# A change to a kernel

A Trainium2 kernel in Tile for eight cores. Each change is traced through the code before it is run; then its result is given, and at the end why.

## The inputs

From the reference program:

~~~python
kernel_name = 'mk_seq_preln_d1_jaxref_r8_710799'
~~~

The reference program's inputs, by name, type and shape, before any split over the cores:

~~~text
L0_attn_hidden_states: bfloat16 [8, 256, 128]
L0_attn_Wq: bfloat16 [128, 128]
L0_attn_Wk: bfloat16 [128, 128]
L0_attn_Wv: bfloat16 [128, 128]
L0_attn_Wb: bfloat16 [4, 128]
L0_attn_qconv_w: bfloat16 [128, 4]
L0_attn_kconv_w: bfloat16 [128, 4]
L0_attn_vconv_w: bfloat16 [128, 4]
L0_attn_fir_short_w: bfloat16 [4, 32, 3]
L0_attn_fir_long_w: bfloat16 [4, 32, 63]
L0_attn_gate_w1: bfloat16 [256, 160]
L0_attn_gate_b1: bfloat16 [256]
L0_attn_gate_w2: bfloat16 [16, 256]
L0_attn_log_temp: bfloat16 [4]
L0_attn_base_bias: bfloat16 [4, 4]
L0_attn_floor_raw: bfloat16 [4, 4]
L0_attn_onorm_w: bfloat16 [32]
L0_attn_Wo: bfloat16 [128, 128]
L0_ffn_Wg: bfloat16 [128, 8]
L0_ffn_W11: bfloat16 [8, 128, 256]
L0_ffn_W12: bfloat16 [8, 128, 256]
L0_ffn_W2: bfloat16 [8, 256, 128]
~~~

## The kernel

This version passes the check below. Parts that the changes do not touch are left out, as marked.

~~~python
import numpy as np
import ml_dtypes
import concourse.bass as bass
import concourse.tile as tile
from concourse import mybir
from concourse.libnrt import PhysicalAddress, get_dma_mask_from_physical, logical_to_physical_core_id
BF = mybir.dt.bfloat16
F32 = mybir.dt.float32
ALU = mybir.AluOpType
AF = mybir.ActivationFunctionType
AX = mybir.AxisListType
EPS_LN = 1e-5
def input_shard_spec():
    return {"L0_attn_hidden_states": (("core_a", "core_b", "hbm"), None, None)}
def _consts():
    p = np.arange(128)[:, None]
    f = np.arange(128)[None, :]
    same = (p // 32) == (f // 32)
    cols = {}
    parts = []
    off = 0
    def add(name, a):
        nonlocal off
        full = np.zeros((128, a.shape[1]), np.float32)
        full[: a.shape[0]] = a
        cols[name] = (off, a.shape[0], a.shape[1])
        parts.append(full)
        off += a.shape[1]
    hs = ((p // 32) == np.arange(4)[None, :]).astype(np.float32)
    i32 = np.arange(32)[None, :]
    add("ident", (p == f).astype(np.float32))
    add("hsel", hs)
    add("negL", -(i32 < (p % 32)).astype(np.float32))
    add("r32", (i32 == (p % 32)).astype(np.float32))
    add("bd", same.astype(np.float32))
    add("maskP", ((p % 32) <= i32).astype(np.float32))
    add("negI", -(p == f).astype(np.float32))
    add("cent", (p == f) - same / 32.0)
    add("hsel32", hs / 32.0)
    add("cen128", (p == f) - np.full((128, 128), 1 / 128.0))
    add("avg", np.full((128, 128), 1 / 128.0))
    for pi in (3, 1, 0):
        for s in range(2):
            m = np.zeros((128, 32), np.float32)
            for h in range(4):
                m[h * 32:(h + 1) * 32, 8 * pi + 2 * h + s] = 1 / 32.0
            add(f"sel{pi}{s}", m)
    add("rep32", (np.arange(32)[:, None] == (f % 32)).astype(np.float32))
    add("ones", np.ones((1, 128), np.float32))
    return np.concatenate(parts, 1), cols
WARM = 6
SEQ = (
# ... lines 53 to 55 left out
HOW = "vpvvvpva"
def kernel(tc, ins, outs):
    nc = tc.nc
    g = {k.replace("L0_attn_", "a_").replace("L0_ffn_", "f_"): v[tuple(slice(None) for _ in v.shape)] for k, v in ins.items()}
    carr, ccols = _consts()
    ctab = nc.inline_tensor(carr.astype(ml_dtypes.bfloat16), name="ctab")
    CW = carr.shape[1]
    CA = 196
    V, S, P, T = nc.vector, nc.scalar, nc.gpsimd, nc.tensor
    LNEXP = "natural_log_exp_and_others"
    with tc.sbuf_pool(name="sb", bufs=1) as sb:
        ob = sb.tile([128, 2, 128], BF, name="ob")
        every = sb.tile([128, 7, 256], BF, name="every")
# ... lines 69 to 89 left out
def _body(tc, nc, g, ctab, ccols, CW, CA, V, S, P, T, LNEXP, sb, ob):
    with tc.psum_pool(name="ps", bufs=1) as pp:
        def ps(shape, dt=F32):
            return pp.tile(shape, dt, name="ps", tag="ps", bufs=8)
        late = _attn(tc, nc, g, ctab, ccols, CW, CA, V, S, P, T, LNEXP, sb, ps)
        _tail(tc, nc, g, ctab, ccols, CW, CA, V, S, P, T, LNEXP, sb, ps, ob, late)
def _attn(tc, nc, g, ctab, ccols, CW, CA, V, S, P, T, LNEXP, sb, ps):
    def st(shape, dt, name, **k):
        return sb.tile(shape, dt, name=name, **k)
    def mm(out, lhsT, rhs, start=True, stop=True):
        T.matmul(out, lhsT, rhs, start=start, stop=stop, skip_group_check=True)
    xt = st([128, 2, 128], BF, "xt")
    ct = st([128, CW], BF, "ct")
    W3 = st([128, 3, 128], BF, "W3")
    cw = st([128, 3, 4], BF, "cw")
    wb = st([4, 128], BF, "wb")
    fw = st([128, 68], BF, "fw")
    P.memset(fw[:, 0:65:64], 0.0)
    gw1 = st([128, 2, 160], BF, "gw1")
    gw2 = st([16, 256], BF, "gw2")
    b1b = st([128, 2], BF, "b1b")
    row = st([1, 36], BF, "row")
    selp = st([128, 6, 128], BF, "selp")
    P.memset(selp[:, :, 32:128], 0.0)
    onw = st([32, 1], BF, "onw")
    wo = st([128, 128], BF, "wo")
    xp = st([128, 2, 128], BF, "xp")
    wg = st([128, 8], BF, "wg")
    w11 = st([128, 8, 256], BF, "w11")
    w12 = st([128, 8, 256], BF, "w12")
    w2 = st([128, 8, 2, 128], BF, "w2")
    S.dma_start(cw[:, 0, :], g["a_kconv_w"][:, :])
    S.dma_start(row[:, 0:4], g["a_log_temp"].unsqueeze(0))
    D = nc.sync.dma_start
    D(xt[:], g["a_hidden_states"][0].rearrange("(t p) d -> p t d", p=128))
# ... lines 125 to 128 left out
    D(wb[:], g["a_Wb"][:, :])
    D(cw[:, 2, :], g["a_qconv_w"][:, :])
    D(W3[:, 2, :], g["a_Wq"][:, :])
    D(fw[:, 1:64], g["a_fir_long_w"].rearrange("h d k -> (h d) k"))
    D(fw[:, 65:68], g["a_fir_short_w"].rearrange("h d k -> (h d) k"))
    D(ct[:, CA:CW], ctab[:, CA:CW])
    so = ccols["sel30"][0]
    D(selp[:, :, 0:32], ctab[:, so:so + 192].rearrange("p (a b) -> p a b", a=6))
    D(row[:, 4:20], g["a_floor_raw"].rearrange("h p -> (h p)").unsqueeze(0))
    D(row[:, 20:36], g["a_base_bias"].rearrange("h p -> (h p)").unsqueeze(0))
    D(gw1[:], g["a_gate_w1"].rearrange("(a p) c -> p a c", p=128))
    D(gw2[:], g["a_gate_w2"][:, :])
    D(b1b[:], g["a_gate_b1"].rearrange("(a p) -> p a", p=128))
    D(onw[:], g["a_onorm_w"].unsqueeze(1))
    D(wo[:], g["a_Wo"][:, :])
    D(xp[:], g["a_hidden_states"][0].rearrange("(p t) d -> p t d", t=2))
    D(wg[:], g["f_Wg"][:, :])
    D(w11[:], g["f_W11"].rearrange("e h i -> h e i"))
    D(w12[:], g["f_W12"].rearrange("e h i -> h e i"))
    D(w2[:], g["f_W2"].rearrange("e (a p) h -> p e a h", p=128))
    def C(name):
        o, rows, w = ccols[name]
        return ct[0:rows, o:o + w]
    ident = C("ident")
    warm = st([128, 512], BF, "warm")
    V.memset(warm[:], 0.0)
# ... lines 155 to 157 left out
    P.memset(epsc[:, 0:1], EPS_LN)
    P.memset(epsc[:, 1:2], 1e-6)
    xnT = st([128, 3 + 256], BF, "xnT")
    PB = st([128, 4, 318], BF, "PB")
    vpad = PB[:, 3, :]
    vT = PB[:, 3, 62:318]
    P.memset(xnT[:, 0:3], 0.0)
    P.memset(PB[:, 3, 0:62], 0.0)
    km = st([128, 8, 128], BF, "km")
    PTx = st([128, 4, 2, 128], BF, "PTx")
    V.memset(km[:], 0.0)
    V.memset(PTx[:], 0.0)
    S.preload_act_table_set(LNEXP)
    wps = ps([128, 512])
    for i in range(WARM):
# ... lines 173 to 182 left out
    S.activation(rs[:], mv[:, :, 1], AF.Ln, bias=epsc[:, 0:1])
    V.scalar_tensor_tensor(ga[:, 0:4], row[:, 0:4], -1.0, row[:, 0:4], ALU.mult, ALU.max)
    S.activation(rs[:], rs[:], AF.Exp, scale=-0.5)
    S.activation(ga[:, 0:4], ga[:, 0:4], AF.Exp, scale=-1.0)
    xn = st([128, 2, 128], BF, "xn")
    for t in range(2):
        V.tensor_scalar(xn[:, t, :], xt[:, t, :], mv[:, t, 0:1], rs[:, t:t + 1], ALU.subtract, ALU.mult)
    dgs, wps3 = [], []
    def wtap_mm(j):
        wp = ps([128, 4, 128])
        mm(wp[:], W3[:, j, :], dgs[j][:])
        wps3.append(wp)
    def diag(j):
        dg = st([128, 4, 128], BF, f"dg{j}")
        P.affine_select(dg[:], cw[:, j, :].unsqueeze(2).to_broadcast([128, 4, 128]),
                        [[0, 4], [1, 128]], ALU.is_equal, 0.0, base=0, channel_multiplier=-1)
        dgs.append(dg)
    M17 = st([128, 32, 17], BF, "M17")
    diag(0)
    diag(1)
    diag(2)
    P.tensor_copy(M17[:], C("r32").unsqueeze(2).to_broadcast([128, 32, 17]))
    w1s = st([128, 256], BF, "w1s")
    P.memset(w1s[:], 0.0)
    nh = st([128, 8], F32, "nh")
    P.memset(nh[:], -0.5)
    Vs = st([128, 4, 316], BF, "Vs")
    P.memset(Vs[:, :, 0:60], 0.0)
    FW = st([128, 4, 17], BF, "FW")
    Wd = st([128, 4, 32, 17], BF, "Wd")
    wt = [st([128, 4, 128], BF, f"wt{j}") for j in range(3)]
    def warmers(n, N=512):
        wps = ps([128, 512])
        for _ in range(n):
            mm(wps[:, 0:N], warm[:, 0:128], warm[:, 0:N])
    wtap_mm(0)
    warmers(1)
    S.copy(wt[0][:], wps3[0][:])
    S.activation(ga[:, 0:4], ga[:, 0:4], AF.Ln, bias=1.0)
    S.preload_act_table_set("silu_and_others")
    tp = ps([128, 2, 128], BF)
    for t in range(2):
        T.transpose(tp[:, t, :], xn[:, t, :], ident)
    V.tensor_copy(xnT[:, 3:259], tp[:].rearrange("p t d -> p (t d)"))
    V.scalar_tensor_tensor(gr[:, 0:4], row[:, 0:4], 0.0, ga[:, 0:4], ALU.max, ALU.add)
    V.tensor_scalar(gr[:, 0:4], gr[:, 0:4], 1e-4, None, ALU.add)
    V.reciprocal(gr[:, 0:4], gr[:, 0:4])
    wbp = ps([128, 4], BF)
    wbT = st([128, 4], BF, "wbT")
    flp = []
    def fwt():
        FWp = ps([128, 4, 17])
        for s in range(4):
            for h in range(4):
                mm(FWp[32 * s:32 * s + 32, h, :], ident[:, 32 * h:32 * h + 32], fw[:, s:s + 65:4], start=(h == 0))
        S.copy(FW[:], FWp[:])
    def fwd(h, E):
        E.tensor_tensor(Wd[:, h], FW[:, h, :].unsqueeze(1).to_broadcast([128, 32, 17]), M17[:], ALU.mult)
    def vsh(x):
        vp = ps([128, 2, 256])
        for hh in range(2):
            h = 2 * x + hh
            for s in range(4):
                mm(vp[32 * s:32 * s + 32, hh, :], ident[:, 32 * h:32 * h + 32], vpad[:, 59 + s:315 + s], start=(hh == 0))
        vsp.append(vp)
    def vsh_ev(x):
        S.copy(Vs[:, 2 * x:2 * x + 2, 60:316], vsp[x][:])
    vsp = []
    firq = list(range(17))
    def fill(n):
        if not flp:
            flp.append(ps([128, 2, 256]))
        fl = flp[0]
        for _ in range(n):
            if not firq:
                return
            m = firq.pop(0)
            for h in range(4):
                hs = slice(32 * h, 32 * h + 32)
                if m < 16:
                    mm(fl[hs, 1, :], Wd[:, h, :, m], Vs[:, h, 4 * m:4 * m + 256], start=(m == 0))
                else:
                    mm(fl[hs, 0, :], Wd[:, h, :, m], Vs[:, h, 60:316], start=False)
    kT = st([128, 256], BF, "kT")
    qT = st([128, 256], BF, "qT")
    cps = []
    def conv(j):
        cp = ps([128, 256])
        for t in range(4):
            mm(cp[:], wt[j][:, t, :], xnT[:, t:t + 256], start=(t == 0), stop=(t == 3))
        cps.append(cp)
    conv(0)
    S.activation(kT[:], cps[0][:], AF.Silu)
    T.transpose(wbp[:], wb[:], ident[0:4, 0:4])
    V.tensor_copy(wbT[:], wbp[:])
    wtap_mm(1)
    S.copy(wt[1][:], wps3[1][:])
    wtap_mm(2)
    small = ps([128, 2, 2, 4])
    for t in range(2):
        mm(small[:, 0, t, :], xnT[:, 3 + 128 * t:131 + 128 * t], wbT[:], start=(t == 0))
    k2 = st([128, 256], BF, "k2")
    V.tensor_mul(k2[:], kT[:], kT[:])
    beta = st([128, 8], F32, "beta")
    S.activation(beta[:], small[:, 0].rearrange("p a b -> p (a b)"), AF.Tanh, scale=0.5)
    S.copy(wt[2][:], wps3[2][:])
    def gram(rhs):
        G = [ps([128, 2, 32]) for _ in range(4)]
        for t in range(2):
            for c in range(4):
                for h in range(4):
                    hs, cs = slice(32 * h, 32 * h + 32), slice(128 * t + 32 * c, 128 * t + 32 * c + 32)
                    mm(G[h][32 * c:32 * c + 32, t, :], kT[hs, cs], rhs[hs, cs])
        return G
    GQ = gram(kT)
    skp = ps([128, 2, 4])
    for t in range(2):
        mm(skp[:, t, :], k2[:, 128 * t:128 * t + 128], C("hsel"))
    ktp = ps([128, 2, 128], BF)
    for t in range(2):
        T.transpose(ktp[:, t, :], kT[:, 128 * t:128 * t + 128], ident)
    conv(1)
    S.activation(vT, cps[1][:], AF.Silu)
    A1 = st([128, 4, 2, 32], F32, "A1")
    nL = C("negL").unsqueeze(1).to_broadcast([128, 2, 32])
    V.tensor_tensor(A1[:, 0], GQ[0][:], nL, ALU.mult)
    V.tensor_tensor(A1[:, 1], GQ[1][:], nL, ALU.mult)
    ske = st([128, 8], F32, "ske")
    V.tensor_scalar(ske[:], skp[:].rearrange("p a b -> p (a b)"), 1e-6, None, ALU.add)
    rk = st([128, 8], F32, "rk")
    P.tensor_tensor(rk[:], ske[:], nh[:], ALU.pow)
    V.tensor_tensor(A1[:, 2], GQ[2][:], nL, ALU.mult)
    dd = st([128, 8], F32, "dd")
    V.reciprocal(dd[:], ske[:])
    V.tensor_tensor(A1[:, 3], GQ[3][:], nL, ALU.mult)
    V.tensor_scalar(beta[:], beta[:], 1.0, 0.5, ALU.add, ALU.mult)
    V.tensor_mul(dd[:], dd[:], beta[:])
    fwt()
    conv(2)
    S.activation(qT[:], cps[2][:], AF.Silu)
    S.activation(gr[:, 4:20], row[:, 4:20], AF.Tanh, scale=0.5)
    vtp = ps([128, 2, 128], BF)
    for t in range(2):
        T.transpose(vtp[:, t, :], vT[:, 128 * t:128 * t + 128], ident)
    X = st([128, 4, 2, 96], BF, "X", tag="X", bufs=2)
    AT = st([128, 4, 2, 32], BF, "AT", tag="AT", bufs=2)
    ddb = dd[:].rearrange("p (t h) -> p h t", t=2).unsqueeze(3).to_broadcast([128, 4, 2, 32])
    rkb = rk[:].rearrange("p (t h) -> p h t", t=2).unsqueeze(3).to_broadcast([128, 4, 2, 32])
    V.tensor_tensor(X[:, :, :, 0:32], A1[:], ddb, ALU.mult)
    V.transpose(AT[:], X[:, :, :, 0:32])
    V.tensor_tensor(X[:, :, :, 64:96], ktp[:].rearrange("p t (h d) -> p h t d", h=4), ddb, ALU.mult)
    kt = st([128, 2, 128], BF, "kt")
    q2 = st([128, 256], BF, "q2")
    P.tensor_scalar(gr[:, 4:20], gr[:, 4:20], 1.0, 0.025, ALU.add, ALU.mult)
    V.tensor_mul(rk[:], rk[:], beta[:])
    V.tensor_copy(kt[:], ktp[:])
    V.tensor_tensor(X[:, :, :, 32:64], vtp[:].rearrange("p t (h d) -> p h t d", h=4), rkb, ALU.mult)
    V.tensor_mul(q2[:], qT[:], qT[:])
    fwd(0, P)
    fwd(1, P)
    W = _gate_weights(tc, C, S, V, P, T, mm, ps, st, ident, gw1, gw2, b1b, row, onw, wo, xt, one1, gr, w1s, wg)
    W["mm"](0)
    PQ = gram(qT)
    PT = st([128, 4, 2, 32], BF, "PT")
    for h in range(4):
        S.copy(PT[:, h], PQ[h][:])
    P.tensor_tensor(PT[:].rearrange("p h t d -> p (h t) d"), PT[:].rearrange("p h t d -> p (h t) d"),
                    C("maskP").unsqueeze(1).to_broadcast([128, 8, 32]), ALU.mult)
    for c in range(4):
        q = slice(32 * c, 32 * c + 32)
        P.tensor_copy(PTx[q, :, :, q], PT[q])
    W["ev"](0)
    fwd(2, V)
    rq = st([128, 256], F32, "rq")
    sqe = st([128, 8], F32, "sqe")
    rqh = st([128, 2, 8], BF, "rqh")
    P4 = st([128, 2, 128, 4], BF, "P4")
    prods = st([128, 4, 4, 256], BF, "prods")
    paths = [PB[:, i, 62:318] for i in range(4)]
    mps = []
    for it in range(5):
        lo = 0 if it < 4 else 32
        SQ = []
        for x in range(2):
            sqt = ps([128, 2, 2, 96])
            hs = slice(2 * x, 2 * x + 2)
            for c in range(4):
                q = slice(32 * c, 32 * c + 32)
                mm(sqt[q, :, :, 32:96], ident[q, q], X[q, hs, :, 32:96], start=True, stop=False)
            for hh in range(2):
                for t in range(2):
                    for c in range(4):
                        q = slice(32 * c, 32 * c + 32)
                        mm(sqt[q, hh, t, lo:96], AT[q, 2 * x + hh, t, :], X[q, 2 * x + hh, t, lo:96], start=False)
            SQ.append(sqt)
            if x == 1 and it < 2:
                vsh(it)
            if x == 0 and it in (2, 4):
                fill(3)
            elif x == 0 and it == 3:
                for i in range(2):
                    mps.append(ps([128, 4, 128]))
                    mm(mps[i][:], ident, C("negI").unsqueeze(1).to_broadcast([128, 4, 128]), start=True, stop=False)
        Xn = st([128, 4, 2, 96], BF, "X", tag="X", bufs=2)
        if it < 4:
            ATn = st([128, 4, 2, 32], BF, "AT", tag="AT", bufs=2)
            S.copy(Xn[:, 0:2, :, 0:32], SQ[0][:, :, :, 0:32])
            S.copy(Xn[:, 0:2, :, 32:96], SQ[0][:, :, :, 32:96])
            V.transpose(ATn[:, 0:2], Xn[:, 0:2, :, 0:32])
            V.tensor_copy(Xn[:, 2:4, :, 0:32], SQ[1][:, :, :, 0:32])
            V.transpose(ATn[:, 2:4], Xn[:, 2:4, :, 0:32])
            if it < 2:
                vsh_ev(it)
            elif it == 2:
                W["ev"](1)
            S.copy(Xn[:, 2:4, :, 32:96], SQ[1][:, :, :, 32:96])
            q = slice(32 * it, 32 * it + 32)
            V.tensor_copy(km[q, it:8:4, :], kt[q, :, :])
            if it == 1:
                fwd(3, V)
            AT = ATn
        else:
            V.tensor_copy(Xn[:, 0:2, :, 32:96], SQ[0][:, :, :, 32:96])
            S.copy(Xn[:, 2:4, :, 32:96], SQ[1][:, :, :, 32:96])
            fill(5)
            S.copy(P4[:, :, :, 3], vtp[:])
        X = Xn
        if it == 0:
            sq = ps([128, 2, 4])
            for t in range(2):
                mm(sq[:, t, :], q2[:, 128 * t:128 * t + 128], C("hsel"))
            V.tensor_scalar(sqe[:], sq[:].rearrange("p a b -> p (a b)"), 1e-6, None, ALU.add)
            P.tensor_tensor(sqe[:], sqe[:], nh[:], ALU.pow)
            P.tensor_copy(rqh[:, 0, :], sqe[:])
            P.tensor_tensor(rqh[:, 1, :], sqe[:], rqh[:, 0, :], ALU.subtract)
            W["norms"]()
            W["rep"]()
        elif it == 1:
            W["mm"](1)
            P.tensor_mul(prods[:, 3, 3, :], paths[3], paths[3])
    MT = st([128, 8, 128], BF, "MT")
    Bp = ps([128, 8, 32])
    def U(h, t):
        return X[:, h, t, 32:64]
    def Wk(h, t):
        return X[:, h, t, 64:96]
    def bmm(c):
        for h in range(4):
            mm(Bp[32 * h:32 * h + 32, c, :], km[:, c, 32 * h:32 * h + 32], U(h, c // 4), start=(c == 0), stop=False)
    bmm(0)
    for t in range(2):
        for h in range(4):
            mm(mps[t][32 * h:32 * h + 32, :, 32 * h:32 * h + 32], Wk(h, t), km[:, 4 * t:4 * t + 4, 32 * h:32 * h + 32], start=False, stop=True)
        for c in range(max(1, 4 * t), min(4 * t + 4, 7)):
            bmm(c)
    fill(3)
    rqp = ps([128, 256])
    Sc = st([128, 8, 32], BF, "Sc")
    V.tensor_copy(Sc[:, 1, :], Bp[:, 0, :])
    S.mul(MT[:, 1, :], mps[0][:, 1, :], -1.0)
    S.mul(MT[:, 2:4, :], mps[0][:, 2:4, :], -1.0)
    S.mul(MT[:, 4:7, :], mps[1][:, 0:3, :], -1.0)
    SBD = st([128, 8, 128], BF, "SBD")
    Qn = st([128, 256], BF, "Qn")
    def sbd(c):
        V.tensor_tensor(SBD[:, c, :].rearrange("p (h d) -> p h d", h=4), Sc[:, c, :].unsqueeze(1).to_broadcast([128, 4, 32]),
                        C("bd").rearrange("p (h d) -> p h d", h=4), ALU.mult)
    def intra(O, part):
        for t in range(2):
            for h in range(4):
                mm(O[32 * h:32 * h + 32, 128 * t:128 * t + 128], (U, Wk)[part](h, t), PTx[:, h, t, :], start=(t == 0), stop=False)
    def squared(src):
        cpx = ps([128, 256])
        mm(cpx[:], C("cent"), src)
        s2 = st([128, 256], BF, "s2", tag="s2", bufs=4)
        S.activation(s2[:], cpx[:], AF.Square)
        return s2
    def p4(i):
        pt_ = ps([128, 2, 128], BF)
        for t in range(2):
            T.transpose(pt_[:, t, :], paths[i][:, 128 * t:128 * t + 128], ident)
        return pt_
    def step(c):
        mm(Bp[:, c, :], MT[:, c, :], Sc[:, c, :], start=False, stop=True)
    def evac(c):
        V.tensor_copy(Sc[:, c + 1, :], Bp[:, c, :])
        if c < 6:
            sbd(c + 1)
    step(1)
    sbd(1)
    for t in range(2):
        for a in range(2):
            for h in range(4):
                mm(rqp[32 * h:32 * h + 32, 128 * t:128 * t + 128], rqh[:, a, 4 * t + h:4 * t + h + 1].to_broadcast([128, 32]), ident, start=(t == 0 and a == 0))
    S.copy(rq[:], rqp[:])
    W["ev"](2)
    S.preload_act_table_set("gelu_and_others")
    W["router"]()
    evac(1)
    step(2)
    Qp = ps([128, 256])
    intra(Qp, 1)
    fill(2)
    W["mm"](2)
    W["ev"](3)
    evac(2)
    step(3)
    fill(17)
    S.copy(PB[:, 0:2, 62:318], flp[0][:])
    evac(3)
    V.tensor_tensor(Qn[:], qT[:], Qp[:], ALU.subtract)
    step(4)
    op = ps([128, 256])
    intra(op, 0)
    s2s = {3: squared(paths[3])}
    evac(4)
    step(5)
    s2s[1] = squared(paths[1])
    s2s[0] = squared(paths[0])
    hps = [ps([128, 256]) for _ in range(2)]
    for a in range(2):
        mm(hps[a][:], W["w1x"][:, 128 * a:128 * a + 128], xnT[:, 3:259], start=True, stop=False)
    evac(5)
    step(6)
    for c in range(1, 7):
        mm(op[:, 32 * c:32 * c + 32], SBD[:, c, :], Qn[:, 32 * c:32 * c + 32], start=False)
    stp = ps([128, 256])
    for n, pi in enumerate((3, 1, 0)):
        mm(stp[:], selp[:, 2 * n, :], paths[pi], start=(n == 0), stop=False)
    evac(6)
    for h in range(4):
        hs = slice(32 * h, 32 * h + 32)
        mm(op[hs, 224:256], Sc[hs, 7, :], Qn[hs, 224:256], start=False)
    dT = paths[2]
    V.tensor_tensor(dT, op[:], rq[:], ALU.mult)
    for n, pi in enumerate((3, 1, 0)):
        mm(stp[:], selp[:, 2 * n + 1, :], s2s[pi][:], start=False, stop=(n == 2))
    s2d = squared(dT)
    stt = st([128, 256], BF, "stt")
    V.tensor_copy(stt[:], stp[:])
    for a in range(2):
        cs = slice(128 * a, 128 * a + 128)
# ... lines 525 to 527 left out
def _tail(tc, nc, g, ctab, ccols, CW, CA, V, S, P, T, LNEXP, sb, ps, ob, L):
    st, mm, C, ident, W, paths, PB, dT, squared, s2d, P4, xp, epsc, wg, w11, w12, w2, p4, warm, prods, hps, vtp = (
        L[k] for k in "st mm C ident W paths PB dT squared s2d P4 xp epsc wg w11 w12 w2 p4 warm prods hps vtp".split())
    def warmers(n, N=512):
        wps = ps([128, 512])
        for _ in range(n):
            mm(wps[:, 0:N], warm[:, 0:128], warm[:, 0:N])
    hmT = st([128, 2, 256], BF, "hmT")
    p40 = p4(0)
    p41 = p4(1)
    S.copy(P4[:, :, :, 0], p40[:])
    lgp = ps([128, 2, 16])
    for t in range(2):
        mm(lgp[:, t, :], C("ones"), W["brow"][:], start=(t == 0), stop=False)
    for a in range(2):
        cs = slice(128 * a, 128 * a + 128)
        mm(hps[a][:], W["w1d"][:, 1, cs], s2d[:], start=False, stop=True)
        S.activation(hmT[:, a, :], hps[a][:], AF.Gelu, bias=W["b1"][:, a:a + 1])
    S.preload_act_table_set(LNEXP)
    p42 = p4(2)
    Gp = ps([128, 2, 4, 4, 4])
    def gmm(i, j):
        for t in range(2):
            for a, b in ({(i, j), (j, i)}):
                mm(Gp[:, t, a, b, :], prods[:, i, j, 128 * t:128 * t + 128], C("hsel32"))
    for i, j in ((0, 0), (0, 3)):
        P.tensor_mul(prods[:, i, j, :], paths[i], paths[j])
    P.tensor_mul(prods[:, 1, 3, :], paths[1], paths[3])
    V.tensor_tensor(prods[:, 2, :, :], PB[:, :, 62:318], dT.unsqueeze(1).to_broadcast([128, 4, 256]), ALU.mult)
    V.tensor_tensor(prods[:, 1, 0:2, :], PB[:, 0:2, 62:318], paths[1].unsqueeze(1).to_broadcast([128, 2, 256]), ALU.mult)
    V.tensor_copy(P4[:, :, :, 2], p42[:])
    V.tensor_copy(P4[:, :, :, 1], p41[:])
    for i, j in ((3, 3), (0, 0), (0, 3), (2, 0), (2, 1), (2, 2), (2, 3)):
        gmm(i, j)
# ... lines 562 to 568 left out
    mx = st([128, 8], F32, "mx")
    V.tensor_reduce(mx[:], lgv, AX.X, ALU.max)
    lg = st([128, 8, 4], F32, "lg")
    V.tensor_tensor(lg[:], lgv, mx[:].unsqueeze(2).to_broadcast([128, 8, 4]), ALU.subtract)
    ex = st([128, 8, 4], F32, "ex")
    S.activation(ex[:], lg[:], AF.Exp)
    Gs_ = st([128, 2, 4, 4, 4], F32, "Gsb")
    V.tensor_scalar(Gs_[:], Gp[:], 1e-5, None, ALU.add)
    se = st([128, 8], F32, "se")
    V.reduce_sum(se[:], ex[:], axis=AX.X)
    fl = st([128, 8, 4], F32, "fl")
    V.tensor_tensor(fl[:], W["floor"].rearrange("p (h k) -> p h k", h=4).unsqueeze(1).to_broadcast([128, 2, 4, 4]),
                    se[:].unsqueeze(2).to_broadcast([128, 8, 4]), ALU.mult)
# ... lines 582 to 616 left out
        cs = slice(128 * t, 128 * t + 128)
# ... lines 618 to 625 left out
        cs = slice(128 * t, 128 * t + 128)
# ... lines 627 to 658 left out
    def gate(e):
        gs[e] = ps([128, 2, 256])
        for a in range(2):
            mm(gs[e][:, a, :], w11[:, e, 128 * a:128 * a + 128], xmT[:])
    def silu(e):
        sgs[e] = st([128, 2, 256], BF, "sg", tag="sg", bufs=8)
        S.activation(sgs[e][:], gs[e][:], AF.Silu)
    def srep(r):
        ss[r] = ps([128, 2, 256], BF)
        for j in range(2):
            for t in range(2):
                T.transpose(ss[r][:, j, 128 * t:128 * t + 128], sc[:, t, 2 * r + j:2 * r + j + 1].to_broadcast([128, 128]), ident)
    def xscale(r):
        V.tensor_tensor(xs[:, 2 * r:2 * r + 2, :], xmT[:].unsqueeze(1).to_broadcast([128, 2, 256]), ss[r][:], ALU.mult)
    def value(e):
        vs[e] = ps([128, 2, 256])
        for a in range(2):
            mm(vs[e][:, a, :], w12[:, e, 128 * a:128 * a + 128], xs[:, e, :])
    def vcopy(e):
        vb = st([128, 2, 256], BF, "vb", tag="vb", bufs=4)
        S.copy(vb[:], vs[e][:])
        vs[e] = vb
    def prod(e):
        ffs[e] = st([128, 2, 256], BF, "ff", tag="ff", bufs=8)
        E = {"v": V, "a": V, "p": P}[HOW[e]]
        E.tensor_tensor(ffs[e][:], sgs[e][:], vs[e][:], ALU.mult)
    left = list(range(8))
    def down(e):
        left.remove(e)
        for t in range(2):
            for a in range(2):
                mm(yacc[t][:], ffs[e][:, a, t:256:2], w2[:, e, a, :], start=False, stop=(not left and a == 1))
# ... lines 691 to 695 left out
def _gate_weights(tc, C, S, V, P, T, mm, ps, st, ident, gw1, gw2, b1b, row, onw, wo, xt, one1, gr, w1s, wg):
    W = {}
    W["w1x"] = st([128, 256], BF, "w1x")
    W["w1s"] = w1s
    W["w1d"] = st([128, 2, 256], BF, "w1d")
    W["w2T"] = st([128, 2, 16], BF, "w2T")
    W["b1"] = st([128, 2], F32, "b1")
    W["woT"] = st([128, 128], BF, "woT")
    W["woTc"] = st([128, 128], BF, "woTc")
    W["xT"] = st([128, 256], BF, "xT")
    W["brow"] = st([1, 16], BF, "brow")
    rt = st([128, 21], F32, "rt")
    wgc = st([128, 8], F32, "wgc")
    wgh = st([128, 2, 8], BF, "wgh")
    w2s = st([128, 32], F32, "w2s")
    P.tensor_copy(W["b1"][:], b1b[:])
    wrep = st([128, 2, 2, 4, 32], BF, "wrep")
    def repl():
        for a in range(2):
            for s in range(2):
                P.tensor_copy(wrep[:, a, s, :, :], gw1[:, a, 144 + s:152:2].unsqueeze(2).to_broadcast([128, 4, 32]))
    bank = {}
    def norms():
        mm(bank[0][:, 288:308], one1[:], gr[:], start=False)
    def wmm(i):
        if i == 0:
            b1 = ps([128, 512])
            for t in range(2):
                mm(b1[:, 128 * t:128 * t + 128], xt[:, t, :], ident, start=(t == 0))
            for a in range(2):
                mm(b1[:, 256 + 16 * a:272 + 16 * a], gw2[:, 128 * a:128 * a + 128], ident[0:16, 0:16], start=False)
            mm(b1[:, 308:309], C("rep32"), onw[:], start=False)
            b2 = ps([128, 2, 2, 128])
            for a in range(2):
                mm(b2[:, 0, a, :], gw1[:, a, 0:128], ident, start=(a == 0))
            for a in range(2):
                mm(b2[0:32, 1, a, :], gw1[:, a, 128:160], ident, start=False)
            bank[0], bank[1] = b1, b2
        elif i == 1:
            wop = ps([128, 3, 128])
            mm(wop[:, 0, :], wo[:], ident, start=True)
            mm(wop[:, 1, :], wo[:], C("cen128"), start=False)
            mm(wop[:, 2, 0:8], C("cen128"), wg[:], start=False)
            bank[2] = wop
        else:
            wdp = ps([128, 2, 256])
            for a in range(2):
                for s in range(2):
                    mm(wdp[:, s, 128 * a:128 * a + 128], wrep[:, a, s, :, :], ident, start=(a == 0 and s == 0))
            bank[3] = wdp
    def evac(i):
        if i == 0:
            S.copy(W["w1x"][:], bank[1][:, 0].rearrange("p a b -> p (a b)"))
            S.copy(W["w1s"][0:32, :], bank[1][0:32, 1].rearrange("p a b -> p (a b)"))
        elif i == 1:
            S.copy(W["xT"][:], bank[0][:, 0:256])
            S.copy(w2s[:], bank[0][:, 256:288])
            S.copy(rt[:], bank[0][:, 288:309])
        elif i == 2:
            S.copy(wgc[:], bank[2][:, 2, 0:8])
            P.tensor_copy(wgh[:, 0, :], wgc[:])
            P.tensor_tensor(wgh[:, 1, :], wgc[:], wgh[:, 0, :], ALU.subtract)
            S.activation(W["woT"][:], bank[2][:, 0, :], AF.Copy, scale=rt[:, 20:21])
            S.activation(W["woTc"][:], bank[2][:, 1, :], AF.Copy, scale=rt[:, 20:21])
            V.tensor_tensor(W["w2T"][:].rearrange("p a (h k) -> p a h k", h=4), w2s[:].rearrange("p (a h k) -> p a h k", a=2, h=4),
                            rt[:, 0:4].unsqueeze(1).unsqueeze(3).to_broadcast([128, 2, 4, 4]), ALU.mult)
            V.tensor_tensor(W["brow"][:].rearrange("p (h k) -> p h k", h=4), row[:, 20:36].rearrange("p (h k) -> p h k", h=4),
                            rt[0:1, 0:4].unsqueeze(2).to_broadcast([1, 4, 4]), ALU.mult)
        else:
            S.mul(W["w1d"][:], bank[3][:], 1.0 / 32.0)
    def router():
        rp = ps([128, 8])
        for a in range(2):
            mm(rp[:], wo[:], wgh[:, a, :], start=(a == 0), stop=(a == 1))
        rm = st([128, 8], F32, "rwm")
        S.activation(rm[:], rp[:], AF.Copy, scale=rt[:, 20:21])
        W["woh"] = woh = st([128, 2, 8], BF, "woh")
        P.tensor_copy(woh[:, 0, :], rm[:])
        P.tensor_tensor(woh[:, 1, :], rm[:], woh[:, 0, :], ALU.subtract)
    W["router"], W["wgh"] = router, wgh
    W["norms"], W["rep"] = norms, repl
    W["mm"], W["ev"] = wmm, evac
# ... lines 778 to 780 left out
~~~

## The check

Each version is built for the chip and then run in the instruction-level simulator with its race detector on. The run must end, and the outputs must be finite and agree with the reference within bounds. A version can fail by a data race, a semaphore race, a deadlock, NaN or inf, wrong values, a read of memory that it has not written, or a refusal by the build. The simulator fills memory that was never written with NaN and refuses most reads of bytes that still belong to an earlier tile. Tile gives a tile its slot at its first write; tiles of one tag take their slots in the order in which the code first writes them, while other ready work may be reordered; a deadlock over slots is found when the kernel is built.

## Change 1, to the kernel above

~~~diff
--- before.py
+++ after.py
@@ -33,7 +33,7 @@
     add("negL", -(i32 < (p % 32)).astype(np.float32))
     add("r32", (i32 == (p % 32)).astype(np.float32))
     add("bd", same.astype(np.float32))
-    add("maskP", ((p % 32) <= i32).astype(np.float32))
+    add("maskQ", (same & (p <= f)).astype(np.float32))
     add("negI", -(p == f).astype(np.float32))
     add("cent", (p == f) - same / 32.0)
     add("hsel32", hs / 32.0)
@@ -103,8 +103,9 @@
     W3 = st([128, 3, 128], BF, "W3")
     cw = st([128, 3, 4], BF, "cw")
     wb = st([4, 128], BF, "wb")
-    fw = st([128, 68], BF, "fw")
-    P.memset(fw[:, 0:65:64], 0.0)
+    fs = st([128, 3], BF, "fs")
+    FW = st([128, 4, 16], BF, "FW")
+    P.memset(FW[0:32, :, 0:1], 0.0)
     gw1 = st([128, 2, 160], BF, "gw1")
     gw2 = st([16, 256], BF, "gw2")
     b1b = st([128, 2], BF, "b1b")
@@ -129,23 +130,23 @@
     D(wb[:], g["a_Wb"][:, :])
     D(cw[:, 2, :], g["a_qconv_w"][:, :])
     D(W3[:, 2, :], g["a_Wq"][:, :])
-    D(fw[:, 1:64], g["a_fir_long_w"].rearrange("h d k -> (h d) k"))
-    D(fw[:, 65:68], g["a_fir_short_w"].rearrange("h d k -> (h d) k"))
     D(ct[:, CA:CW], ctab[:, CA:CW])
+    D(row[:, 4:20], g["a_floor_raw"].rearrange("h p -> (h p)").unsqueeze(0))
+    D(gw1[:], g["a_gate_w1"].rearrange("(a p) c -> p a c", p=128))
+    D(gw2[:], g["a_gate_w2"][:, :])
+    D(fs[:], g["a_fir_short_w"].rearrange("h d k -> (h d) k"))
+    fl_ = g["a_fir_long_w"].rearrange("h d k -> d h k")
+    D(FW[0:32, :, 1:16], fl_[:, :, 0:15])
+    for s in range(1, 4):
+        D(FW[32 * s:32 * s + 32, :, :], fl_[:, :, 16 * s - 1:16 * s + 15])
     so = ccols["sel30"][0]
     D(selp[:, :, 0:32], ctab[:, so:so + 192].rearrange("p (a b) -> p a b", a=6))
-    D(row[:, 4:20], g["a_floor_raw"].rearrange("h p -> (h p)").unsqueeze(0))
-    D(row[:, 20:36], g["a_base_bias"].rearrange("h p -> (h p)").unsqueeze(0))
-    D(gw1[:], g["a_gate_w1"].rearrange("(a p) c -> p a c", p=128))
-    D(gw2[:], g["a_gate_w2"][:, :])
     D(b1b[:], g["a_gate_b1"].rearrange("(a p) -> p a", p=128))
     D(onw[:], g["a_onorm_w"].unsqueeze(1))
+    D(row[:, 20:36], g["a_base_bias"].rearrange("h p -> (h p)").unsqueeze(0))
     D(wo[:], g["a_Wo"][:, :])
     D(xp[:], g["a_hidden_states"][0].rearrange("(p t) d -> p t d", t=2))
     D(wg[:], g["f_Wg"][:, :])
-    D(w11[:], g["f_W11"].rearrange("e h i -> h e i"))
-    D(w12[:], g["f_W12"].rearrange("e h i -> h e i"))
-    D(w2[:], g["f_W2"].rearrange("e (a p) h -> p e a h", p=128))
     def C(name):
         o, rows, w = ccols[name]
         return ct[0:rows, o:o + w]
@@ -158,15 +159,14 @@
     P.memset(epsc[:, 0:1], EPS_LN)
     P.memset(epsc[:, 1:2], 1e-6)
     xnT = st([128, 3 + 256], BF, "xnT")
-    PB = st([128, 4, 318], BF, "PB")
+    PB = st([128, 4, 320], BF, "PB")
     vpad = PB[:, 3, :]
-    vT = PB[:, 3, 62:318]
+    vT = PB[:, 3, 64:320]
     P.memset(xnT[:, 0:3], 0.0)
-    P.memset(PB[:, 3, 0:62], 0.0)
+    P.memset(PB[:, 3, 0:64], 0.0)
     km = st([128, 8, 128], BF, "km")
     PTx = st([128, 4, 2, 128], BF, "PTx")
     V.memset(km[:], 0.0)
-    V.memset(PTx[:], 0.0)
     S.preload_act_table_set(LNEXP)
     wps = ps([128, 512])
     for i in range(WARM):
@@ -197,19 +197,18 @@
         P.affine_select(dg[:], cw[:, j, :].unsqueeze(2).to_broadcast([128, 4, 128]),
                         [[0, 4], [1, 128]], ALU.is_equal, 0.0, base=0, channel_multiplier=-1)
         dgs.append(dg)
-    M17 = st([128, 32, 17], BF, "M17")
+    M16 = st([128, 32, 16], BF, "M16")
     diag(0)
     diag(1)
     diag(2)
-    P.tensor_copy(M17[:], C("r32").unsqueeze(2).to_broadcast([128, 32, 17]))
+    P.tensor_copy(M16[:], C("r32").unsqueeze(2).to_broadcast([128, 32, 16]))
     w1s = st([128, 256], BF, "w1s")
     P.memset(w1s[:], 0.0)
     nh = st([128, 8], F32, "nh")
     P.memset(nh[:], -0.5)
-    Vs = st([128, 4, 316], BF, "Vs")
-    P.memset(Vs[:, :, 0:60], 0.0)
-    FW = st([128, 4, 17], BF, "FW")
-    Wd = st([128, 4, 32, 17], BF, "Wd")
+    fs32 = st([128, 3], F32, "fs32")
+    Vs = st([128, 4, 272], BF, "Vs")
+    Wd = st([128, 4, 32, 16], BF, "Wd")
     wt = [st([128, 4, 128], BF, f"wt{j}") for j in range(3)]
     def warmers(n, N=512):
         wps = ps([128, 512])
@@ -230,39 +229,19 @@
     wbp = ps([128, 4], BF)
     wbT = st([128, 4], BF, "wbT")
     flp = []
-    def fwt():
-        FWp = ps([128, 4, 17])
-        for s in range(4):
-            for h in range(4):
-                mm(FWp[32 * s:32 * s + 32, h, :], ident[:, 32 * h:32 * h + 32], fw[:, s:s + 65:4], start=(h == 0))
-        S.copy(FW[:], FWp[:])
     def fwd(h, E):
-        E.tensor_tensor(Wd[:, h], FW[:, h, :].unsqueeze(1).to_broadcast([128, 32, 17]), M17[:], ALU.mult)
-    def vsh(x):
-        vp = ps([128, 2, 256])
-        for hh in range(2):
-            h = 2 * x + hh
-            for s in range(4):
-                mm(vp[32 * s:32 * s + 32, hh, :], ident[:, 32 * h:32 * h + 32], vpad[:, 59 + s:315 + s], start=(hh == 0))
-        vsp.append(vp)
-    def vsh_ev(x):
-        S.copy(Vs[:, 2 * x:2 * x + 2, 60:316], vsp[x][:])
-    vsp = []
-    firq = list(range(17))
+        E.tensor_tensor(Wd[:, h], FW[:, h, :].unsqueeze(1).to_broadcast([128, 32, 16]), M16[:], ALU.mult)
+    firq = list(range(16))
     def fill(n):
         if not flp:
-            flp.append(ps([128, 2, 256]))
+            flp.append(ps([128, 256]))
         fl = flp[0]
         for _ in range(n):
             if not firq:
                 return
             m = firq.pop(0)
             for h in range(4):
-                hs = slice(32 * h, 32 * h + 32)
-                if m < 16:
-                    mm(fl[hs, 1, :], Wd[:, h, :, m], Vs[:, h, 4 * m:4 * m + 256], start=(m == 0))
-                else:
-                    mm(fl[hs, 0, :], Wd[:, h, :, m], Vs[:, h, 60:316], start=False)
+                mm(fl[32 * h:32 * h + 32, :], Wd[:, h, :, m], Vs[:, h, m:m + 256], start=(m == 0))
     kT = st([128, 256], BF, "kT")
     qT = st([128, 256], BF, "qT")
     cps = []
@@ -286,18 +265,16 @@
     beta = st([128, 8], F32, "beta")
     S.activation(beta[:], small[:, 0].rearrange("p a b -> p (a b)"), AF.Tanh, scale=0.5)
     S.copy(wt[2][:], wps3[2][:])
-    def gram(rhs):
-        G = [ps([128, 2, 32]) for _ in range(4)]
-        for t in range(2):
-            for c in range(4):
-                for h in range(4):
-                    hs, cs = slice(32 * h, 32 * h + 32), slice(128 * t + 32 * c, 128 * t + 32 * c + 32)
-                    mm(G[h][32 * c:32 * c + 32, t, :], kT[hs, cs], rhs[hs, cs])
-        return G
-    GQ = gram(kT)
+    GQ = [ps([128, 2, 32]) for _ in range(4)]
     skp = ps([128, 2, 4])
     for t in range(2):
-        mm(skp[:, t, :], k2[:, 128 * t:128 * t + 128], C("hsel"))
+        for c in range(4):
+            for h in range(4):
+                hs, cs = slice(32 * h, 32 * h + 32), slice(128 * t + 32 * c, 128 * t + 32 * c + 32)
+                mm(GQ[h][32 * c:32 * c + 32, t, :], kT[hs, cs], kT[hs, cs])
+        if t == 0:
+            for u in range(2):
+                mm(skp[:, u, :], k2[:, 128 * u:128 * u + 128], C("hsel"))
     ktp = ps([128, 2, 128], BF)
     for t in range(2):
         T.transpose(ktp[:, t, :], kT[:, 128 * t:128 * t + 128], ident)
@@ -317,10 +294,16 @@
     V.tensor_tensor(A1[:, 3], GQ[3][:], nL, ALU.mult)
     V.tensor_scalar(beta[:], beta[:], 1.0, 0.5, ALU.add, ALU.mult)
     V.tensor_mul(dd[:], dd[:], beta[:])
-    fwt()
     conv(2)
     S.activation(qT[:], cps[2][:], AF.Silu)
     S.activation(gr[:, 4:20], row[:, 4:20], AF.Tanh, scale=0.5)
+    vdr = nc.dram_tensor("vdr", (4, 32, 320), BF, kind="Internal")
+    D(vdr[:, :, :].rearrange("h d j -> (h d) j"), PB[:, 3, :])
+    for s in range(4):
+        D(Vs[32 * s:32 * s + 32, :, 0:271], vdr[:, :, 16 * s + 1:16 * s + 272].rearrange("h d j -> d h j"))
+    D(w11[:], g["f_W11"].rearrange("e h i -> h e i"))
+    D(w12[:], g["f_W12"].rearrange("e h i -> h e i"))
+    D(w2[:], g["f_W2"].rearrange("e (a p) h -> p e a h", p=128))
     vtp = ps([128, 2, 128], BF)
     for t in range(2):
         T.transpose(vtp[:, t, :], vT[:, 128 * t:128 * t + 128], ident)
@@ -340,25 +323,28 @@
     V.tensor_mul(q2[:], qT[:], qT[:])
     fwd(0, P)
     fwd(1, P)
+    fwd(2, P)
+    fwd(3, P)
+    P.tensor_copy(fs32[:], fs[:])
     W = _gate_weights(tc, C, S, V, P, T, mm, ps, st, ident, gw1, gw2, b1b, row, onw, wo, xt, one1, gr, w1s, wg)
+    PTr = st([128, 4, 2, 128], BF, "PTr")
+    for x in range(2):
+        PQ = ps([128, 2, 2, 128])
+        for hh in range(2):
+            hs = slice(64 * x + 32 * hh, 64 * x + 32 * hh + 32)
+            for t in range(2):
+                cs = slice(128 * t, 128 * t + 128)
+                mm(PQ[:, hh, t, :], kT[hs, cs], qT[hs, cs])
+        S.copy(PTr[:, 2 * x:2 * x + 2], PQ[:])
+    P4 = st([128, 2, 128, 4], BF, "P4")
+    S.copy(P4[:, :, :, 3], vtp[:])
     W["mm"](0)
-    PQ = gram(qT)
-    PT = st([128, 4, 2, 32], BF, "PT")
-    for h in range(4):
-        S.copy(PT[:, h], PQ[h][:])
-    P.tensor_tensor(PT[:].rearrange("p h t d -> p (h t) d"), PT[:].rearrange("p h t d -> p (h t) d"),
-                    C("maskP").unsqueeze(1).to_broadcast([128, 8, 32]), ALU.mult)
-    for c in range(4):
-        q = slice(32 * c, 32 * c + 32)
-        P.tensor_copy(PTx[q, :, :, q], PT[q])
-    W["ev"](0)
-    fwd(2, V)
     rq = st([128, 256], F32, "rq")
     sqe = st([128, 8], F32, "sqe")
     rqh = st([128, 2, 8], BF, "rqh")
-    P4 = st([128, 2, 128, 4], BF, "P4")
+    rqx = st([128, 2, 8, 32], BF, "rqx")
     prods = st([128, 4, 4, 256], BF, "prods")
-    paths = [PB[:, i, 62:318] for i in range(4)]
+    paths = [PB[:, i, 64:320] for i in range(4)]
     mps = []
     for it in range(5):
         lo = 0 if it < 4 else 32
@@ -366,20 +352,14 @@
         for x in range(2):
             sqt = ps([128, 2, 2, 96])
             hs = slice(2 * x, 2 * x + 2)
-            for c in range(4):
-                q = slice(32 * c, 32 * c + 32)
-                mm(sqt[q, :, :, 32:96], ident[q, q], X[q, hs, :, 32:96], start=True, stop=False)
+            mm(sqt[:, :, :, 32:96], ident, X[:, hs, :, 32:96], start=True, stop=False)
             for hh in range(2):
                 for t in range(2):
                     for c in range(4):
                         q = slice(32 * c, 32 * c + 32)
                         mm(sqt[q, hh, t, lo:96], AT[q, 2 * x + hh, t, :], X[q, 2 * x + hh, t, lo:96], start=False)
             SQ.append(sqt)
-            if x == 1 and it < 2:
-                vsh(it)
-            if x == 0 and it in (2, 4):
-                fill(3)
-            elif x == 0 and it == 3:
+            if x == 0 and it == 3:
                 for i in range(2):
                     mps.append(ps([128, 4, 128]))
                     mm(mps[i][:], ident, C("negI").unsqueeze(1).to_broadcast([128, 4, 128]), start=True, stop=False)
@@ -391,21 +371,18 @@
             V.transpose(ATn[:, 0:2], Xn[:, 0:2, :, 0:32])
             V.tensor_copy(Xn[:, 2:4, :, 0:32], SQ[1][:, :, :, 0:32])
             V.transpose(ATn[:, 2:4], Xn[:, 2:4, :, 0:32])
-            if it < 2:
-                vsh_ev(it)
-            elif it == 2:
-                W["ev"](1)
             S.copy(Xn[:, 2:4, :, 32:96], SQ[1][:, :, :, 32:96])
+            W["ev"](it)
             q = slice(32 * it, 32 * it + 32)
             V.tensor_copy(km[q, it:8:4, :], kt[q, :, :])
             if it == 1:
-                fwd(3, V)
+                V.tensor_scalar(PB[:, 0, 64:320], PB[:, 3, 62:318], fs32[:, 0:1], None, ALU.mult)
+            elif it > 1:
+                V.scalar_tensor_tensor(PB[:, 0, 64:320], PB[:, 3, 61 + it:317 + it], fs32[:, it - 1:it], PB[:, 0, 64:320], ALU.mult, ALU.add)
             AT = ATn
         else:
             V.tensor_copy(Xn[:, 0:2, :, 32:96], SQ[0][:, :, :, 32:96])
             S.copy(Xn[:, 2:4, :, 32:96], SQ[1][:, :, :, 32:96])
-            fill(5)
-            S.copy(P4[:, :, :, 3], vtp[:])
         X = Xn
         if it == 0:
             sq = ps([128, 2, 4])
@@ -415,11 +392,11 @@
             P.tensor_tensor(sqe[:], sqe[:], nh[:], ALU.pow)
             P.tensor_copy(rqh[:, 0, :], sqe[:])
             P.tensor_tensor(rqh[:, 1, :], sqe[:], rqh[:, 0, :], ALU.subtract)
+            P.tensor_copy(rqx[:], rqh[:].unsqueeze(3).to_broadcast([128, 2, 8, 32]))
             W["norms"]()
             W["rep"]()
-        elif it == 1:
-            W["mm"](1)
-            P.tensor_mul(prods[:, 3, 3, :], paths[3], paths[3])
+            for i, j in ((3, 3), (0, 0), (0, 3)):
+                P.tensor_mul(prods[:, i, j, :], paths[i], paths[j])
     MT = st([128, 8, 128], BF, "MT")
     Bp = ps([128, 8, 32])
     def U(h, t):
@@ -429,19 +406,20 @@
     def bmm(c):
         for h in range(4):
             mm(Bp[32 * h:32 * h + 32, c, :], km[:, c, 32 * h:32 * h + 32], U(h, c // 4), start=(c == 0), stop=False)
-    bmm(0)
     for t in range(2):
         for h in range(4):
             mm(mps[t][32 * h:32 * h + 32, :, 32 * h:32 * h + 32], Wk(h, t), km[:, 4 * t:4 * t + 4, 32 * h:32 * h + 32], start=False, stop=True)
-        for c in range(max(1, 4 * t), min(4 * t + 4, 7)):
+        for c in range(4 * t, min(4 * t + 4, 7)):
             bmm(c)
-    fill(3)
-    rqp = ps([128, 256])
     Sc = st([128, 8, 32], BF, "Sc")
+    S.mul(MT[:, 1, :], mps[0][:, 1, :], -1.0)
     V.tensor_copy(Sc[:, 1, :], Bp[:, 0, :])
-    S.mul(MT[:, 1, :], mps[0][:, 1, :], -1.0)
     S.mul(MT[:, 2:4, :], mps[0][:, 2:4, :], -1.0)
     S.mul(MT[:, 4:7, :], mps[1][:, 0:3, :], -1.0)
+    mq = C("maskQ").unsqueeze(1).to_broadcast([128, 4, 128])
+    for x in range(2):
+        V.tensor_tensor(PTx[:, 2 * x:2 * x + 2].rearrange("p h t d -> p (h t) d"), PTr[:, 2 * x:2 * x + 2].rearrange("p h t d -> p (h t) d"), mq, ALU.mult)
+    rqp = ps([128, 256])
     SBD = st([128, 8, 128], BF, "SBD")
     Qn = st([128, 256], BF, "Qn")
     def sbd(c):
@@ -468,37 +446,38 @@
         V.tensor_copy(Sc[:, c + 1, :], Bp[:, c, :])
         if c < 6:
             sbd(c + 1)
+    fill(4)
     step(1)
     sbd(1)
+    W["mm"](1)
     for t in range(2):
         for a in range(2):
-            for h in range(4):
-                mm(rqp[32 * h:32 * h + 32, 128 * t:128 * t + 128], rqh[:, a, 4 * t + h:4 * t + h + 1].to_broadcast([128, 32]), ident, start=(t == 0 and a == 0))
+            mm(rqp[:, 128 * t:128 * t + 128], rqx[:, a, 4 * t:4 * t + 4, :], ident, start=(t == 0 and a == 0))
     S.copy(rq[:], rqp[:])
-    W["ev"](2)
     S.preload_act_table_set("gelu_and_others")
-    W["router"]()
     evac(1)
+    fill(3)
     step(2)
     Qp = ps([128, 256])
     intra(Qp, 1)
-    fill(2)
+    W["ev"](4)
+    evac(2)
+    fill(3)
+    step(3)
     W["mm"](2)
-    W["ev"](3)
-    evac(2)
-    step(3)
-    fill(17)
-    S.copy(PB[:, 0:2, 62:318], flp[0][:])
+    W["ev"](5)
+    fill(6)
+    S.copy(PB[:, 1, 64:320], flp[0][:])
     evac(3)
     V.tensor_tensor(Qn[:], qT[:], Qp[:], ALU.subtract)
     step(4)
     op = ps([128, 256])
     intra(op, 0)
     s2s = {3: squared(paths[3])}
+    s2s[0] = squared(paths[0])
     evac(4)
     step(5)
     s2s[1] = squared(paths[1])
-    s2s[0] = squared(paths[0])
     hps = [ps([128, 256]) for _ in range(2)]
     for a in range(2):
         mm(hps[a][:], W["w1x"][:, 128 * a:128 * a + 128], xnT[:, 3:259], start=True, stop=False)
@@ -550,11 +529,10 @@
         for t in range(2):
             for a, b in ({(i, j), (j, i)}):
                 mm(Gp[:, t, a, b, :], prods[:, i, j, 128 * t:128 * t + 128], C("hsel32"))
-    for i, j in ((0, 0), (0, 3)):
-        P.tensor_mul(prods[:, i, j, :], paths[i], paths[j])
     P.tensor_mul(prods[:, 1, 3, :], paths[1], paths[3])
-    V.tensor_tensor(prods[:, 2, :, :], PB[:, :, 62:318], dT.unsqueeze(1).to_broadcast([128, 4, 256]), ALU.mult)
-    V.tensor_tensor(prods[:, 1, 0:2, :], PB[:, 0:2, 62:318], paths[1].unsqueeze(1).to_broadcast([128, 2, 256]), ALU.mult)
+    W["router"]()
+    V.tensor_tensor(prods[:, 2, :, :], PB[:, :, 64:320], dT.unsqueeze(1).to_broadcast([128, 4, 256]), ALU.mult)
+    V.tensor_tensor(prods[:, 1, 0:2, :], PB[:, 0:2, 64:320], paths[1].unsqueeze(1).to_broadcast([128, 2, 256]), ALU.mult)
     V.tensor_copy(P4[:, :, :, 2], p42[:])
     V.tensor_copy(P4[:, :, :, 1], p41[:])
     for i, j in ((3, 3), (0, 0), (0, 3), (2, 0), (2, 1), (2, 2), (2, 3)):
@@ -717,6 +695,7 @@
     bank = {}
     def norms():
         mm(bank[0][:, 288:308], one1[:], gr[:], start=False)
+        mm(bank[0][:, 308:309], C("rep32"), onw[:], start=False)
     def wmm(i):
         if i == 0:
             b1 = ps([128, 512])
@@ -724,7 +703,6 @@
                 mm(b1[:, 128 * t:128 * t + 128], xt[:, t, :], ident, start=(t == 0))
             for a in range(2):
                 mm(b1[:, 256 + 16 * a:272 + 16 * a], gw2[:, 128 * a:128 * a + 128], ident[0:16, 0:16], start=False)
-            mm(b1[:, 308:309], C("rep32"), onw[:], start=False)
             b2 = ps([128, 2, 2, 128])
             for a in range(2):
                 mm(b2[:, 0, a, :], gw1[:, a, 0:128], ident, start=(a == 0))
@@ -745,13 +723,15 @@
             bank[3] = wdp
     def evac(i):
         if i == 0:
-            S.copy(W["w1x"][:], bank[1][:, 0].rearrange("p a b -> p (a b)"))
-            S.copy(W["w1s"][0:32, :], bank[1][0:32, 1].rearrange("p a b -> p (a b)"))
+            S.copy(W["xT"][:], bank[0][:, 0:256])
         elif i == 1:
-            S.copy(W["xT"][:], bank[0][:, 0:256])
             S.copy(w2s[:], bank[0][:, 256:288])
             S.copy(rt[:], bank[0][:, 288:309])
         elif i == 2:
+            S.copy(W["w1x"][:], bank[1][:, 0].rearrange("p a b -> p (a b)"))
+        elif i == 3:
+            S.copy(W["w1s"][0:32, :], bank[1][0:32, 1].rearrange("p a b -> p (a b)"))
+        elif i == 4:
             S.copy(wgc[:], bank[2][:, 2, 0:8])
             P.tensor_copy(wgh[:, 0, :], wgc[:])
             P.tensor_tensor(wgh[:, 1, :], wgc[:], wgh[:, 0, :], ALU.subtract)
~~~

### Trace

1. Hunks, in order.
 - `_consts`: `maskP` (32 columns) becomes `maskQ` (128 columns).
 - Tiles: `fw` goes; `fs` [128,3] and `FW` [128,4,16] appear, with a memset of `FW[0:32, :, 0:1]`.
 - DMAs: the FIR weights go straight into `FW` and `fs`, others move, and `w11`, `w12`, `w2` load later.
 - `PB` grows from 318 to 320 columns, with data at 64:320. The `PTx` memset goes.
 - `M17` becomes `M16`, `Vs` becomes [128,4,272], and `fs32` is new.
 - `fwt`, `vsh` and `vsh_ev` go. `fill` now has 16 steps into a [128,256] bank.
 - `gram` is inlined for `GQ`, and `skp` moves between its two halves.
 - `vdr` in DRAM is written from `PB[:, 3, :]` and read four times into `Vs`.
 - All four `fwd` calls run on Pool; `PQ` becomes two banks copied to `PTr`; the `P4` copy moves up.
 - The loop has a full-width identity matmul, `W["ev"](it)`, the short FIR on `V` into `PB[:, 0, 64:320]`, `rqx`, and three products.
 - After the loop: the `maskQ` multiply, a new `fill` and `W["mm"]` order, and `rqp` through `rqx`.
 - Tail: `router` moves and two products are removed. In `_gate_weights`, the `onw` matmul moves to `norms` and the evacuations are renumbered.

2. `maskQ` is `(same & (p <= f))`, shape [128,128], so `add` takes it. The old mask was `(p % 32) <= i32`, placed in diagonal blocks of `PTx`. The new product covers all of `PTx[:, h, t, :]` with zeros outside the block. Rows are key positions, columns query positions. Every `PTx` element is written before `intra(Qp, 1)`, so the dropped memset leaves no gap.

3. Is the long FIR still the same filter? `FW` on group s holds w[16s−1+m], with m=0 of s=0 zeroed. `Vs` on group s holds `vdr` column 16s+1+x, which is v[16s+x−63]. At m and t the product is w[16s−1+m] · v[t+16s+m−63]. With j=16s−1+m this is w[j]·v[t+j−62], and j=62 meets v[t]. The last group ends at j=48−1+15=62. `Vs[:, h, m:m + 256]` reaches column 271 exclusive at m=15, and 0:271 is written. For s=3 the source is 49:320, inside 320. The filter holds.

4. The short FIR: it=1 reads `PB[:, 3, 62:318]`, v[t−2], with `fs32[:, 0:1]`. it=2 reads 63:319 with tap 1, and it=3 reads 64:320 with tap 2. Causal order is right. `fs32` is written by `P.tensor_copy(fs32[:], fs[:])` before the loop. The first write of `PB[:, 0, 64:320]` is therefore at it=1.

5. `vdr` round trip: `D(vdr...)` reads columns 0:320 of `PB[:, 3, :]`; the memset fills 0:64 and the Silu fills 64:320. The reads of `vdr` follow on the same queue. The Trainium skill says a same-queue DMA does not order a dependent one, so a completion wait is required. Tile supplies semaphores from tracked accesses; whether a tensor declared with `nc.dram_tensor` is tracked is not shown by the kernel. This remains possible, not shown.

6. `PQ`: `mm(PQ[:, hh, t, :], kT[hs, cs], qT[hs, cs])`. For x=0, hh=0 uses rows 0:32 and hh=1 uses rows 32:64. `PQ` is 2·2·128·4 = 2048 bytes, exactly one bank, and both write all four quadrants of it. The old `gram` gave each head its own bank `G[h]`. Do two row tiles now write one bank? Yes: the hh=0, t=1 matmul is followed at once by the hh=1, t=0 matmul on a different row tile. The Trainium skill's PSUM page says that different row tiles may not access one bank at the same time and that software must prevent it. Queue order alone does not cover this case. It is a real hardware hazard; whether the simulator's detector models overlap inside TensorE is not settled by the lines.

7. The widened `mm(sqt[:, :, :, 32:96], ident, X[:, hs, :, 32:96], ...)` uses all rows and sets the same columns. The following `AT[q, ...]` matmuls pair row tile c with quadrant c, so those tiles meet no shared quadrant. At `lo=0`, columns 0:32 have clear bits after the start and are overwritten first.

8. The products. The loop stands at the indentation of `W["rep"]()` under `if it == 0:`, since `elif it == 1:` was removed:
 `for i, j in ((3, 3), (0, 0), (0, 3)): P.tensor_mul(prods[:, i, j, :], paths[i], paths[j])`.
 Trip (3,3) reads `PB[:, 3, 64:320]`, written by Silu. Trip (0,0) reads `paths[0]`, that is `PB[:, 0, 64:320]`. Who wrote it by then? At it=0 neither branch of `if it == 1 ... elif it > 1` runs. The memset covers only `PB[:, 3, 0:64]`, the Silu only row 3, and the old `S.copy(PB[:, 0:2, 62:318], flp[0][:])` is now `PB[:, 1, 64:320]` much later. No printed line writes row 0 earlier.

9. Could scheduling move the write in front? The read precedes the it=1 write in the code, so Tile records write-after-read and the `V.tensor_scalar` waits for Pool. The unwritten bytes are read on every schedule. `PB` already has its slot from the memset, so the tile itself exists. Memory never written is NaN in the simulator, and trips (0,0) and (0,3) would read it. No later line rewrites those products, as the tail's copies were deleted.

10. The remaining places. `rqx` viewed as [128, 4·32] is a 128-column stationary operand; column 32h+d takes head h, as the old code did. The `onw` matmul in `norms` writes `bank[0][:, 308:309]` before `W["ev"](1)` copies 288:309. `W["rep"]` runs before `W["mm"](2)`. `W["mm"](1)` precedes `W["ev"](4)`, and `wgh` precedes `router` in the tail.

11. PSUM slots: b1 is released after `W["ev"](1)` and b2 after `W["ev"](3)`. After the loop `Bp`, `flp`, `bank[2]`, `rqp`, `Qp` and `wdp` make six of eight, with the `mps` pair released by the `MT` copies. No cycle appears in the printed order. For SBUF, `fw`, `PT` and 176 bytes per partition of `Vs` [128,4,·] per head go, while `PTr` adds 2 KiB and `rqx` 1 KiB; growth is small.

12. Ranking. The row-tile sharing in step 6 and the `vdr` ordering in step 5 depend on overlap or on tracking that the lines do not settle. The read of `PB[:, 0, 64:320]` at it=0 is certain on every schedule. The expected failure is a read of never-written memory at `P.tensor_mul(prods[:, 0, 0, :], ...)`, visible as NaN if it is not refused outright.

Verdict before the run: it reads memory that it has not written, or goes out of bounds (chance of passing: 4 in 100).

### Result

The version failed with a data race.

~~~text
concourse.bass_interp.WorkerRaceCondition: Worker process crashed during simulation: 1 (exit code 1), 2 (exit code 1), 3 (exit code 1), 4 (exit code 1), 5 (exit code 1), 6 (exit code 1), 7 (exit code 1), 8 (exit code 1)
Worker 1 raised bass_rust.PsumBankConflict: PSUM bank conflict (core 0): PE WRITE(ps_357) and the earlier PE WRITE(ps_357) both use PSUM bank 7, partitions 0-31, and nothing orders them: the earlier instruction is PE instruction #134 and engine PE is only synchronized with PE instructions through #126. PSUM collision: two Tensor Engine matmuls from different row tiles (stationary operands at SBUF partitions 0 and 32, tiling mode 32x128) write the same PSUM bank quadrant (partitions 0-127 and 0-127) without ordering. The PE array runs different row tiles of one tiling mode concurrently; on trn2 [cut]
Prior Instruction I-359 :  PE Matmult out=[dt.float32@ps_357_set+128:[[512, 128], [1, 128]]] in=[dt.bfloat16@qT_224_set+128:[[256, 32], [1, 128]], dt.bfloat16@kT_223_set+128:[[256, 32], [1, 128]]] start_tensor_calc=True stop_tensor_calc=True tile_size=(32, 128) tile_position=(0, 0) ldweights=False  layer=timed_kernel
Current Instruction I-360 :  PE Matmult out=[dt.float32@ps_357_set+256:[[512, 128], [1, 128]]] in=[dt.bfloat16@qT_224_set+8192:[[256, 32], [1, 128]], dt.bfloat16@kT_223_set+8192:[[256, 32], [1, 128]]] start_tensor_calc=True stop_tensor_calc=True tile_size=(32, 128) tile_position=(32, 0) ldweights=False  layer=timed_kernel
Prior Instruction Traceback:
File "kernel.py", line 70, in kernel
_body(tc, nc, g, ctab, ccols, CW, CA, V, S, P, T, LNEXP, sb, ob)
File "kernel.py", line 94, in _body
late = _attn(tc, nc, g, ctab, ccols, CW, CA, V, S, P, T, LNEXP, sb, ps)
File "kernel.py", line 337, in _attn
mm(PQ[:, hh, t, :], kT[hs, cs], qT[hs, cs])
~~~

## Trying a fix

Step 6 found this fault: instructions I-359 (`hh=0`, `t=1`, `tile_position=(0, 0)`) and I-360 (`hh=1`, `t=0`, `(32, 0)`) both write `ps_357`, bank 7. Each head needs its own bank. Steps 8 and 9 found a second fault, the early read of `paths[0]`, mended too.

~~~diff
--- before.py
+++ after.py
@@ -329,12 +329,11 @@
     W = _gate_weights(tc, C, S, V, P, T, mm, ps, st, ident, gw1, gw2, b1b, row, onw, wo, xt, one1, gr, w1s, wg)
     PTr = st([128, 4, 2, 128], BF, "PTr")
-    for x in range(2):
-        PQ = ps([128, 2, 2, 128])
-        for hh in range(2):
-            hs = slice(64 * x + 32 * hh, 64 * x + 32 * hh + 32)
-            for t in range(2):
-                cs = slice(128 * t, 128 * t + 128)
-                mm(PQ[:, hh, t, :], kT[hs, cs], qT[hs, cs])
-        S.copy(PTr[:, 2 * x:2 * x + 2], PQ[:])
+    for h in range(4):
+        PQ = ps([128, 2, 128])
+        hs = slice(32 * h, 32 * h + 32)
+        for t in range(2):
+            cs = slice(128 * t, 128 * t + 128)
+            mm(PQ[:, t, :], kT[hs, cs], qT[hs, cs])
+        S.copy(PTr[:, h], PQ[:])
     P4 = st([128, 2, 128, 4], BF, "P4")
     S.copy(P4[:, :, :, 3], vtp[:])
@@ -396,4 +395,5 @@
             W["norms"]()
             W["rep"]()
+        elif it == 3:
             for i, j in ((3, 3), (0, 0), (0, 3)):
                 P.tensor_mul(prods[:, i, j, :], paths[i], paths[j])
~~~

Each `PQ` tile now receives only one row tile, and live tiles never share a bank. Four such tiles with `vtp` take five of the eight slots, so a slot deadlock is unlikely. At `it == 3` the products follow the third tap of the short filter, so `paths[0]` is complete. The remaining risks are the `vdr` round trip through DRAM, whose tracking the printed lines do not show, and bf16 rounding of the short filter's partial sums. Chance of passing: 77 in 100.

The patched version passed the check.

The run confirms that the version with both hunks passes; neither hunk was tested alone, and it was not run on a chip. The patch cures the fault: each `PQ` bank now meets one row tile. It gives up the packing of two heads into one tile and one copy, so four `S.copy` calls fill `PTr` in place of two. Full-width queries, `PTr` and the `maskQ` multiply stay. The `vdr` risk named in the forecast did not show.

## Why change 1 failed

The deciding rule is on the Trainium skill's PSUM page: different row tiles may not access one bank at the same time, and software has to keep them apart. Disjoint columns do not help. The collisions measured there are per bank and quadrant, and both matmuls here write all four quadrants. Before the change, `gram(qT)` gave each head its own `G[h]`, so one bank met one row tile.

That page measured error 1004 at four or more fp32 columns per matmul; here there are 128, so the same error is to be expected on a chip. This kernel on a chip: not run.

The second fault has its own rule: a read that stands in the code before the first write of its bytes is not helped by scheduling, because the later write waits for the read. `paths[0]` was such a read at it=0, and never-written memory is NaN in the simulator.

The trace in hindsight. Step 6 found the cause and quoted the rule. Step 12 then ranked it below step 9, on the doubt that step 6 had put as "whether the simulator's detector models overlap inside TensorE is not settled", and so named the wrong expected failure. The check names a race detector, and the skill page calls this a hardware error, so the hazard could have been ranked higher on the code alone.

The `PQ` matmuls also stand in the code before `for it in range(5):`, while the unwritten read is inside it, though code order alone does not fix the order between engines.

Steps 8 and 9 describe a real second fault. The patched version moves the three products to `elif it == 3:`, after that trip's last tap of the short filter, so it lacks the fault. What the check would have said of that fault alone: not run.

Step 11 has a wrong number: `Vs` shrank by 4·(316−272)·2 = 352 bytes per partition, which is 88 per head, not 176. The `vdr` round trip of step 5 passed unchanged in the simulator.

To carry over. When matmuls whose operands span fewer than 128 partitions and start in different row tiles of one tiling mode write one PSUM bank, check that no two row tiles write the same bank and quadrant without a wait or an explicit drain between them, even at disjoint columns.
